# A change to a kernel

A Trainium2 kernel in raw Bass. Each change is traced through the code before it is run; then its result is given, and at the end why.

## The inputs

From the reference program:

~~~python
kernel_name = 'mk_adj_ffn_d2_adj_r2_53ece6'
~~~

The reference program's inputs, by name, type and shape:

~~~text
x: float32 [128, 64, 128]
adj: float32 [128, 64, 64]
L0_gnn_fc_w: float32 [128, 1024]
L0_gnn_fc_b: float32 [1024]
L0_gnn_q_w: float32 [128, 1]
L0_gnn_q_b: float32 [1]
L0_gnn_k_w: float32 [128, 1]
L0_gnn_k_b: float32 [1]
L0_gnn_fp_w: float32 [1024, 128]
L0_gnn_fp_b: float32 [128]
L0_ffn_route_id: int32 [64]
L0_ffn_Wi: float32 [256, 128]
L0_ffn_bi: float32 [256]
L0_ffn_Wr: float32 [2, 16, 256, 256]
L0_ffn_br: float32 [2, 16, 256]
L0_ffn_Ws: float32 [2, 1, 256, 256]
L0_ffn_bs: float32 [2, 1, 256]
L0_ffn_Wo: float32 [128, 256]
L0_ffn_bo: float32 [128]
L1_gnn_W: float32 [128, 128]
L1_gnn_b: float32 [128]
L1_ffn_W_gat: float32 [128, 16]
L1_ffn_att_src: float32 [4, 4]
L1_ffn_att_dst: float32 [4, 4]
L1_ffn_b_gat: float32 [16]
L1_ffn_ln_gamma: float32 [16]
L1_ffn_ln_beta: float32 [16]
L1_ffn_W1: float32 [4, 128, 256]
L1_ffn_b1: float32 [4, 256]
L1_ffn_W2: float32 [4, 256, 128]
L1_ffn_b2: float32 [4, 128]
L1_ffn_edge_index: int32 [2, 524288]
~~~

## The kernel

This version passes the check below. Parts that the changes do not touch are left out, as marked.

~~~python
from contextlib import ExitStack
import concourse.bass as bass
from concourse import mybir
F32 = mybir.dt.float32
BF16 = mybir.dt.bfloat16
I32 = mybir.dt.int32
U32 = mybir.dt.uint32
ALU = mybir.AluOpType
ACT = mybir.ActivationFunctionType
AX = mybir.AxisListType
P = 128
NODES = 8192
HI = NODES // P
EDGES = 524288
EPP = EDGES // P
SEGS = 4
SEG = EPP // SEGS
ROUNDS = 11
SLOTS = 8 * ROUNDS
COLS = SEGS * SLOTS
EPOCHS = -(-SEG // SLOTS)
LIST = EPOCHS * COLS
BATCH = 8
# ... lines 24 to 31 stand in the diff
        def ps(name, shape, dt=F32):
            return ctx.enter_context(nc.psum_tensor("e_" + name, shape, dt))
        def sem(name):
            return ctx.enter_context(nc.semaphore("e_" + name))
        src = sb("src", [P, SEG], I32)
        dst = sb("dst", [P, SEG], I32)
# ... lines 38 to 40 left out
        lo = sb("lo", [P, EPP], BF16)
        hi = sb("hi", [P, EPP], BF16)
        tmp = sb("tmp", [P, SEG], I32)
        counts = sb("counts", [P, SEGS])
# ... lines 45 to 51 left out
        iota_i = sb("iota_i", [P, P], I32)
        iota = sb("iota", [P, P], BF16)
        ident = sb("ident", [P, P], BF16)
# ... lines 55 to 62 stand in the diff
        dec2 = sb("dec2", [P, COLS], I32)
# ... lines 64 to 69 stand in the diff
        hi8 = sb("hi8", [P, 2, BATCH], I32)
        lo8b = sb("lo8b", [P, 2, BATCH], BF16)
        hi8b = sb("hi8b", [P, 2, BATCH], BF16)
        same = sb("same", [P, 2, BATCH, P], BF16)
        loT = sb("loT", [P, 2, BATCH, P])
        hist = sb("hist", [P, 2, HI])
# ... lines 76 to 82 stand in the diff
        ps_loT = ps("ps_loT", [P, BATCH, P], BF16)
        loaded = [sem(f"loaded{s}") for s in range(SEGS)]
# ... lines 85 to 96 stand in the diff
            @block.sync
            def _(sp):
                for s in range(SEGS):
                    if s:
                        sp.wait_ge(decoded, s)
# ... lines 102 to 110 stand in the diff
                nc.gpsimd.iota(edge_steps[:, :], pattern=[[SLOTS, EPOCHS]], base=0, channel_multiplier=0,
                               allow_small_or_imprecise_dtypes=True).then_inc(consts, 1)
                nc.gpsimd.memset(ident[:, :], 0.0).then_inc(consts, 1)
                nc.gpsimd.memset(ident_hi[:, :], 0.0).then_inc(consts, 1)
                nc.gpsimd.memset(later[:, :], 0.0).then_inc(consts, 1)
# ... lines 116 to 127 left out
            def _(dve):
                def link(ins):
                    steps[0] += 1
                    ins.then_inc(chain, 1)
                    dve.wait_ge(chain, steps[0])
                for s in range(SEGS):
# ... lines 134 to 147 left out
                    link(nc.vector.tensor_scalar(mask[:, :], src[:, :], float(NODES - 1), 256.0, ALU.is_lt, ALU.mult))
                    link(nc.vector.tensor_tensor(hi[:, q], tmp[:, :], mask[:, :], ALU.add))
# ... lines 150 to 165 stand in the diff
                link(nc.vector.tensor_reduce(n_epochs_f[:, :], edge_steps[:, :], AX.X, ALU.add))
# ... lines 167 to 190 stand in the diff
            @block.vector
            def _(dve):
                ne = dve.value_load(n_epochs[0:1, 0:1], min_val=1, max_val=EPOCHS)
# ... lines 194 to 216 left out
                    def link(ins):
                        nonlocal k
                        k += 1
                        ins.then_inc(chain2, 1)
                        dve.wait_ge(chain2, ep * N2 + k)
# ... lines 222 to 236 left out
        rows = sem("rows")
# ... lines 238 to 242 left out
        ranked = sem("ranked")
        rchain = sem("rchain")
        lstored = sem("lstored")
        rstored = sem("rstored")
        topped = sem("topped")
        last_steps = sem("last_steps")
# ... lines 249 to 262 stand in the diff
                nc.gpsimd.partition_all_reduce(top_rank[:, 1:2], top_rank[:, 0:1], P,
                                               bass.bass_isa.ReduceOp.max).then_inc(topped, 1)
            @block.tensor
            def _(pe):
                n = pe.value_load(n_epochs[0:1, 1:2], min_val=1, max_val=EPOCHS * BPE // 2)
                nc.tensor.matmul(ps_hist[:, 0:HI], zeros[:, :], zeros[:, 0:HI], start=True, stop=False,
                                 skip_group_check=True).then_inc(hist_up, 1)
# ... lines 270 to 298 left out
            def _(act):
                act.sem_inc(loT_sb, 1)
                n = act.value_load(n_epochs[0:1, 1:2], min_val=1, max_val=EPOCHS * BPE // 2)
                with act.Fori(0, n) as i:
                    for u in (0, 1):
                        g = 2 * i + u
                        act.wait_ge(loT_ps, g + 1)
                        nc.scalar.copy(loT[:, u], ps_loT[:, :, :]).then_inc(loT_sb, 1)
                        for k in range(BATCH):
                            act.wait_ge(hist_up, g * BATCH + k + 1)
                            nc.scalar.copy(hist[:, k % 2], ps_hist[:, 0:HI]).then_inc(hist_sb, 1)
            @block.vector
            def _(dve):
# ... lines 312 to 321 left out
                    def link(ins):
                        nonlocal k
                        k += 1
                        ins.then_inc(dchain, 1)
                        dve.wait_ge(dchain, i * NC + k)
# ... lines 327 to 340 left out
                    def link(ins):
                        nonlocal k
                        k += 1
                        ins.then_inc(rchain, 1)
                        dve.wait_ge(rchain, i * NR + k)
# ... lines 346 to 355 left out
                with dve.Fori(0, n) as i:
                    onehots(i, 0, 0)
# ... lines 358 to 372 stand in the diff
                dve.sem_inc(topped, 1)
# ... lines 374 to 379 left out
TILES = NODES // P
DIM = 128
HEADS = 8
NB = 64
# ... lines 384 to 390 left out
GH = 4
GE = 4
GAT = GH * GE
ROW = GAT + GH
COLS24 = GAT + 2 * GH
def node_layers(nc, w, x_all, hg_all, xT_dram, table):
    with ExitStack() as ctx:
        def sb(name, shape, dt=F32):
            return ctx.enter_context(nc.sbuf_tensor("n_" + name, shape, dt))
        def ps(name, shape, dt=F32):
            return ctx.enter_context(nc.psum_tensor("n_" + name, shape, dt))
        def sem(name):
            return ctx.enter_context(nc.semaphore("n_" + name))
        M = sb("M", [P, HEADS, DIM])
# ... lines 405 to 416 left out
        ones = sb("ones", [1, P])
# ... lines 418 to 424 left out
        A = [ps_all[u][0] for u in (0, 1)]
        Z = [ps_all[u][1] for u in (0, 1)]
        U = [[ps_all[u][2], ps_all[u][3]] for u in (0, 1)]
        wdram = nc.dram_tensor("n_weff", [EXP0, P, WROW], F32).ap()
        with ExitStack() as tctx:
            def tsb(name, shape, dt=F32):
                return tctx.enter_context(nc.sbuf_tensor("s_" + name, shape, dt))
# ... lines 432 to 437 left out
            small = tsb("small", [1, 2 * DIM])
# ... lines 439 to 447 left out
            consts = tsem("consts")
# ... lines 449 to 515 left out
                    def link(ins):
                        k[0] += 1
                        ins.then_inc(chain, 1)
                        dve.wait_ge(chain, k[0])
# ... lines 520 to 554 left out
                def _(pe):
                    pe.wait_ge(folded, 1)
                    for h in range(HEADS):
                        nc.tensor.matmul(A[h // 4][:, (h % 4) * DIM:(h % 4 + 1) * DIM], fcT[:, h], fp[:, h],
                                         start=True, stop=True)
                        nc.tensor.matmul(Z[0][:, 2 * h:2 * h + 2], fcT[:, h], qk[:, 0:2], start=True, stop=True)
                    for h in range(HEADS):
                        nc.tensor.matmul(Z[1][0:1, 0:DIM], fcb[:, h:h + 1], fp[:, h], start=(h == 0),
                                         stop=(h == HEADS - 1))
                    nc.tensor.matmul(Z[1][0:1, DIM:DIM + HEADS], qk[:, 2:3], fcb[:, :], start=True,
                                     stop=True).then_inc(folded, 1)
# ... lines 566 to 586 left out
        prime = sb("prime", [1, 2, TILES], I32)
        VT = sb("VT", [P, 2, P])
        NCH = 42
        S = {n: sem(n) for n in (
            "dve", "init", "consts2", "ve_ready", "rstd_ready", "f_ready", "tr", "fT_ready", "kq", "q_in_sel", "kd_ready",
            "z_ready", "sub", "exp", "attn", "atT_ps", "atT_sb", "U_ps", "UT0", "UT1", "y", "neg", "sig",
            "H1", "h1r", "L1", "h2r", "L2", "h3r", "fo", "w_ready0", "w_ready1", "L2free", "fd", "V", "Vsb",
            "gnn", "carrier", "hg", "hg_sb", "xT0", "xT1", "stored")}
# ... lines 595 to 598 left out
        with nc.Block() as block:
# ... lines 600 to 648 left out
                    def link(ins):
                        nonlocal cnt
                        cnt += 1
                        ins.then_inc(S["dve"], 1)
                        dve.wait_ge(S["dve"], i * NCH + cnt)
# ... lines 654 to 656 left out
                            dve.sem_inc(S["carrier"], 1)
                            link(nc.vector.bn_stats(stats[:, u], xt))
                            dve.sem_inc(S["carrier"], 1)
# ... lines 660 to 773 left out
            def _(pe):
# ... lines 775 to 777 left out
                with pe.Fori(0, TILES // 2) as i:
# ... lines 779 to 797 left out
                        pe.sem_inc(S["carrier"], 1)
# ... lines 799 to 854 left out
                    tr(2, lambda u: (S["f_ready"], 6 * i + 4 + u + 1))
# ... lines 856 to 870 stand in the diff
        def sem(name):
            return ctx.enter_context(nc.semaphore("m_" + name))
        slots = nc.dram_tensor("m_slots", [CAP, ROW], F32).ap()
        Y = nc.dram_tensor("m_Y", [TILES, P, GE * DIM], F32).ap()
        counts = sb("counts", [P, 4], I32)
        m0 = sb("m0", [P, TILES, GH])
        den = sb("den", [P, TILES, GH])
        num = sb("num", [P, TILES, GAT])
        t4 = sb("t4", [P, TILES, GH])
        t4b = sb("t4b", [P, TILES, GH])
# ... lines 881 to 883 left out
        with nc.Block() as block:
            @block.sync
            def _(sp):
                sp.dma_start(counts[:, :], counts_dram).then_inc(cload, 16)
                sp.wait_ge(cload, 16)
        with ExitStack() as c1:
# ... lines 890 to 899 stand in the diff
            b2 = sb1("b2", [1, GE * DIM])
            ones = sb1("ones", [1, P])
# ... lines 902 to 921 stand in the diff
            mx = sb1("mx", [P, GT, GH])
            m1 = sb1("m1", [P, GT, GH])
            sc = sb1("sc", [P, GT, GH])
            prod = sb1("prod", [P, GT * K * GAT])
# ... lines 926 to 935 stand in the diff
            HALF = "(t p k) c -> p t (k c)"
# ... lines 937 to 946 stand in the diff
                        for g in range(GROUPS):
# ... lines 948 to 953 stand in the diff
                            sp.wait_ge(S["ellfree"], ro * GROUPS + g + 1)
                            sp.dma_start(ell[:, u].rearrange("p (t n) -> p t n", t=GT),
                                         sl[:, g * GT:(g + 1) * GT]).then_inc(els[u], 16)
                        sp.wait_ge(S["ellfree"], ro * GROUPS + GROUPS + 2)
                        sp.sem_inc(S["carrier"], 1)
                @block.gpsimd
                def _(pool):
# ... lines 961 to 992 stand in the diff
                    cnt = [0]
                    def link(ins):
                        cnt[0] += 1
                        ins.then_inc(S["dve"], 1)
                        dve.wait_ge(S["dve"], cnt[0])
                    def bt(ap):
                        return ap.unsqueeze(2).to_broadcast([P, TILES, GH])
# ... lines 1000 to 1006 stand in the diff
                    link(nc.vector.tensor_tensor(zc[:, :, :], adst,
                                                 last[:, GAT:ROW].unsqueeze(1).to_broadcast([P, TILES, GH]), ALU.add))
# ... lines 1009 to 1017 left out
                    dve.sem_inc(S["init"], 1)
# ... lines 1019 to 1021 left out
                    for h in range(GH):
                        q = slice(h * GE, (h + 1) * GE)
                        link(nc.vector.tensor_tensor(num[:, :, q], hg_all[:, :, q], t4[:, :, h:h + 1].to_broadcast([P, TILES, GE]), ALU.mult))
                        link(nc.vector.tensor_tensor(prod[:, 0:TILES * GE].rearrange("p (t e) -> p t e", t=TILES),
                                                     last[:, q].unsqueeze(1).to_broadcast([P, TILES, GE]),
# ... lines 1027 to 1064 stand in the diff
                            gk += 1
                            ins.then_inc(S["dvg"], 1)
                            dve.wait_ge(S["dvg"], ro * NG + gk)
                        for g in range(GROUPS):
# ... lines 1069 to 1093 left out
                            dve.sem_inc(S["ellfree"], 1)
                            link(nc.vector.tensor_reduce(part[:, :, :], prod[:, :].rearrange("p (t k f) -> p t f k", t=GT, k=K),
                                                         AX.X, ALU.add))
# ... lines 1097 to 1108 stand in the diff
                            pe.wait_ge(xls[u], 16 * (i + 1))
                            for c in range(GE * 2):
                                pe.wait_ge(S["gelu"], g * 8 + c + 1)
# ... lines 1112 to 1127 stand in the diff
                                     (w2[:, :, :, :].rearrange("p e c o -> p (e c) o"),
                                      w["W2"].rearrange("e (c p) o -> p (e c) o", p=P)),
# ... lines 1130 to 1139 stand in the diff
                    nc.scalar.activation(t4[:, :, :], t4[:, :, :], ACT.Exp).then_inc(S["init"], 1)
                    nc.scalar.activation(t4b[:, :, :], t4b[:, :, :], ACT.Exp).then_inc(S["init"], 1)
                    act.wait_ge(S["wl"], 64)
                    def groups(i, more):
                        for u in (0, 1):
                            g = 2 * i + u
                            for c in range(GE * 2):
# ... lines 1147 to 1149 left out
                                nc.scalar.activation(hh[:, c], ps1[c % 4][:, :], ACT.Gelu, bias=b1[:, c:c + 1]).then_inc(S["gelu"], 1)
                            if more:
                                act.dma_start(xg[:, u], xT_dram[:, bass.ds((g + 2) * MG, MG)]).then_inc(xls[u], 16)
# ... lines 1153 to 1160 stand in the diff
                    with act.Fori(0, pairs - 1) as i:
                        groups(i, True)
                    groups(pairs - 1, False)
                    for t in range(4):
                        act.wait_ge(yst[t], 16 * (NODES // MG) + 16)
                    nr = act.value_load(counts[0:1, 2:3], min_val=1, max_val=EDGES // K)
                    with act.Fori(0, nr) as ro:
                        for g in range(GROUPS):
                            act.wait_ge(S["ex_in"], ro * GROUPS + g + 1)
                            nc.scalar.activation(sc[:, :, :], sc[:, :, :], ACT.Exp)
                            nc.scalar.activation(zk[:, :], zk[:, :], ACT.Exp).then_inc(S["ex_out"], 1)
        with ExitStack() as c2:
            def sb2(name, shape, dt=F32):
                return c2.enter_context(nc.sbuf_tensor("m2_" + name, shape, dt))
# ... lines 1175 to 1193 left out
            with nc.Block() as block:
                @block.sync
                def _(sp):
                    for dst, src in ((bg, w["b_gat"]), (gam, w["gamma"]), (bet, w["beta"])):
                        sp.dma_start(dst[:, :], src.partition_broadcast(P)).then_inc(S2["ld"], 16)
                    with sp.Fori(0, TILES // NY) as i:
                        for t in range(NY):
                            sp.wait_ge(S2["yfree"], i * NY + t + 1)
                            sp.sem_inc(S2["carrier"], 1)
                            sp.dma_start(yl[:, t], Y[bass.ds(i * NY + t, 1)].squeeze(0)).then_inc(ys[t], 16)
                    for t in range(NY):
                        sp.wait_ge(ys[t], 16 * (TILES // NY))
                @block.gpsimd
                def _(pool):
                    nc.gpsimd.memset(hf[:, :], -0.5).then_inc(S2["pw"], 1)
                    pool.wait_ge(S2["pw"], 2)
                    nc.gpsimd.tensor_tensor(r2[:, :], r1[:, :], hf[:, :], ALU.pow).then_inc(S2["pwd"], 1)
                @block.scalar
                def _(act):
                    act.wait_ge(S2["ex"], 1)
                    nc.scalar.activation(g4[:, :, :], g4[:, :, :], ACT.Exp).then_inc(S2["exd"], 1)
                    with act.Fori(0, TILES // OG) as i:
                        act.wait_ge(S2["comb"], OG * i + OG)
                        act.dma_start(xo[:, bass.ds(i * OG, OG)], x_all[:, bass.ds(i * OG, OG)]).then_inc(S2["stored"], 16)
                    act.wait_ge(S2["stored"], 16 * (TILES // OG))
                @block.vector
                def _(dve):
                    cnt = [0]
                    def link(ins):
                        cnt[0] += 1
                        ins.then_inc(S2["dve"], 1)
                        dve.wait_ge(S2["dve"], cnt[0])
# ... lines 1226 to 1267 left out
                    with dve.Fori(0, TILES // NY) as i:
                        for t in range(NY):
                            dve.wait_ge(ys[t], 16 * (i + 1))
                            xt = x_all[:, bass.ds(i * NY + t, 1), :].squeeze(1)
                            for e in range(GE):
                                gs = g4[:, bass.ds(i * NY + t, 1), e:e + 1].squeeze(1)
                                ins = nc.vector.scalar_tensor_tensor(out=xt, in0=yl[:, t, e * DIM:(e + 1) * DIM], scalar=gs,
# ... lines 1275 to 1279 left out
                            dve.sem_inc(S2["yfree"], 1)
_ARGS = ("x", "adj", "adjT", "fcT", "fp", "fcbT", "q_w", "k_w", "q_b", "k_b", "fp_b", "WiT", "biT", "WoT", "bo", "gWT",
         "gb", "Wgat", "att_src", "att_dst", "route", "WsT", "bsT", "WrT", "brT", "b_gat", "gamma", "beta", "W1", "b1T",
# ... lines 1283 to 1298 stand in the diff
    from concourse.bass_utils import run_bass_kernel_spmd
    g = {k: np.asarray(v) for k, v in inputs.items()}
# ... lines 1301 to 1334 left out
~~~

## The check

Each version is built for the chip and then run in the instruction-level simulator with its race detector on. The run must end, and the outputs must be finite and agree with the reference within bounds. A version can fail by a data race, a semaphore race, a deadlock, NaN or inf, wrong values, a read of memory that it has not written, or a refusal by the build. The simulator fills memory that was never written with NaN and refuses most reads of bytes that still belong to an earlier tile. The race detector takes semaphore waits and drains, with what follows from them, as order. Queue order serves between TensorE's matmuls and transposes, except in the row-tile case below; on another engine it does not order a compute instruction's write after an earlier compute instruction's read, whatever the distance. It also counts as data races, when nothing orders them, two engines on one PSUM bank and 32-partition quadrant, reads included; two matmuls from different row tiles of one tiling mode into one bank and quadrant; and two Pool instructions in which different Q7 cores both read or both write the same 16 partitions, the cores being counted from each operand's start partition. A wait on an engine's compute instruction covers its earlier compute instructions. Most reads of SBUF or PSUM bytes last written under another tensor's name are refused, padding included.

## Change 1, to the kernel above

~~~diff
--- before.py
+++ after.py
@@ -24,8 +24,9 @@
 BPE = COLS // BATCH
 HB = 16
 TAG = 0x20000000
+K = 16
 SB = 13
-def sort_edges(nc, edge_index, n_clamped, lists, counts_out):
+def sort_edges(nc, edge_index, hist_keys, lists, counts_out):
     with ExitStack() as ctx:
         def sb(name, shape, dt=F32):
             return ctx.enter_context(nc.sbuf_tensor("e_" + name, shape, dt))
@@ -55,8 +56,8 @@
         ident_hi = sb("ident_hi", [P, P], BF16)
         later = sb("later", [P, P], BF16)
         zeros = sb("zeros", [P, P], BF16)
-        oh_lo = sb("oh_lo", [P, 2, HB, P], BF16)
-        oh_hi = sb("oh_hi", [P, 2, HB, HI], BF16)
+        oh_lo = sb("oh_lo", [P, 2, BATCH, P], BF16)
+        oh_hi = sb("oh_hi", [P, 2, BATCH, HI], BF16)
         picked = sb("picked", [P, COLS])
         picked_i = picked[:, :].bitcast(I32)
         dec = sb("dec", [P, COLS], I32)
@@ -64,6 +65,7 @@
         node_d = sb("node_d", [P, LIST])
         node_s = sb("node_s", [P, LIST], I32)
         rank = sb("rank", [P, LIST])
+        slotf = sb("slotf", [P, LIST])
         d8 = sb("d8", [P, 2, BATCH])
         d8i = sb("d8i", [P, 2, BATCH], I32)
         lo8 = sb("lo8", [P, 2, BATCH], I32)
@@ -76,7 +78,6 @@
         before = sb("before", [P, 2, BATCH])
         inside = sb("inside", [P, 2, BATCH])
         masked = sb("masked", [P, 2, BATCH, HI])
-        clamped = sb("clamped", [P, HI])
         ps_hist = ps("ps_hist", [P, 512])
         ps_row = ps("ps_row", [P, 2, BATCH, P])
         ps_base = ps("ps_base", [P, 2, BATCH, HI])
@@ -85,12 +86,8 @@
         consts = sem("consts")
         decoded = sem("decoded")
         chain = sem("chain")
-        made = sem("onehots_made")
-        free = sem("onehots_free")
-        hdone = sem("clamped_hist_done")
         counted = sem("counted")
         maxed = sem("maxed")
-        ready = sem("epochs_ready")
         stored = sem("stored")
         steps = [0]
         with nc.Block() as block:
@@ -102,9 +99,10 @@
                     e = edge_index.rearrange("two (p e) -> two p e", p=P)
                     sp.dma_start(src[:, :], e[0, :, s * SEG:(s + 1) * SEG]).then_inc(loaded[s], 16)
                     sp.dma_start(dst[:, :], e[1, :, s * SEG:(s + 1) * SEG]).then_inc(loaded[s], 16)
-                sp.wait_ge(ready, 2)
-                sp.dma_start(n_clamped, clamped[:, :]).then_inc(stored, 16)
-                sp.wait_ge(stored, 16)
+                sp.wait_ge(decoded, SEGS)
+                sp.dma_start(hist_keys[0], lo[:, :]).then_inc(stored, 16)
+                sp.dma_start(hist_keys[1], hi[:, :]).then_inc(stored, 16)
+                sp.wait_ge(stored, 32)
             @block.gpsimd
             def _(pool):
                 nc.gpsimd.iota(iota_i[:, :], pattern=[[1, P]], base=0, channel_multiplier=0).then_inc(consts, 1)
@@ -150,16 +148,6 @@
                     dve.sem_inc(decoded, 1)
                 dve.sem_inc(counted, 1)
                 dve.wait_ge(consts, 11)
-                with dve.Fori(0, EPP // HB // 2) as i:
-                    for u in (0, 1):
-                        q = bass.ds((2 * i + u) * HB, HB)
-                        dve.wait_ge(free, 2 * i + u + 1)
-                        nc.vector.tensor_tensor(oh_lo[:, u], lo[:, q].unsqueeze(2).to_broadcast([P, HB, P]),
-                                                iota[:, :].unsqueeze(1).to_broadcast([P, HB, P]),
-                                                ALU.is_equal).then_inc(made, 1)
-                        nc.vector.tensor_tensor(oh_hi[:, u], hi[:, q].unsqueeze(2).to_broadcast([P, HB, HI]),
-                                                iota[:, 0:HI].unsqueeze(1).to_broadcast([P, HB, HI]),
-                                                ALU.is_equal).then_inc(made, 1)
                 dve.wait_ge(maxed, 1)
                 link(nc.vector.tensor_reduce(top[:, :], countmax[:, :], AX.X, ALU.max))
                 link(nc.vector.tensor_scalar(edge_steps[:, :], edge_steps[:, :], top[:, 0:1], None, ALU.is_lt))
@@ -167,24 +155,6 @@
                 link(nc.vector.tensor_scalar(n_epochs_f[:, :], n_epochs_f[:, :], 1.0, None, ALU.max))
                 link(nc.vector.tensor_copy(n_epochs[:, 0:1], n_epochs_f[:, :]))
                 link(nc.vector.tensor_scalar(n_epochs[:, 1:2], n_epochs_f[:, :], float(BPE // 2), None, ALU.mult))
-                dve.sem_inc(ready, 1)
-                dve.wait_ge(hdone, 1)
-                nc.vector.tensor_copy(clamped[:, :], ps_hist[:, 0:HI]).then_inc(ready, 1)
-            @block.tensor
-            def _(pe):
-                pe.sem_inc(free, 2)
-                pe.wait_ge(consts, 11)
-                nc.tensor.matmul(ps_hist[:, 0:HI], zeros[:, :], zeros[:, 0:HI], start=True, stop=False,
-                                 skip_group_check=True)
-                with pe.Fori(0, EPP // HB // 2) as i:
-                    for u in (0, 1):
-                        pe.wait_ge(made, 2 * (2 * i + u + 1))
-                        for k in range(HB):
-                            mm = nc.tensor.matmul(ps_hist[:, 0:HI], oh_lo[:, u, k], oh_hi[:, u, k], start=False,
-                                                  stop=False, skip_group_check=True)
-                        mm.then_inc(free, 1)
-                nc.tensor.matmul(ps_hist[:, 0:HI], zeros[:, :], zeros[:, 0:HI], start=False, stop=True,
-                                 skip_group_check=True).then_inc(hdone, 1)
         carrier = sem("carrier")
         chain2 = sem("chain2")
         with nc.Block() as block:
@@ -249,14 +219,14 @@
         with nc.Block() as block:
             @block.sync
             def _(sp):
-                sp.dma_start(lists[0], node_d[:, :]).then_inc(lstored, 16)
                 sp.dma_start(lists[1], node_s[:, :].bitcast(F32)).then_inc(lstored, 16)
                 sp.wait_ge(ranked, 1)
                 sp.dma_start(lists[2], rank[:, :]).then_inc(rstored, 16)
+                sp.dma_start(lists[0], slotf[:, :]).then_inc(rstored, 16)
                 sp.wait_ge(ranked, 2)
                 sp.dma_start(counts_out, n_epochs[:, :]).then_inc(rstored, 16)
-                sp.wait_ge(lstored, 32)
-                sp.wait_ge(rstored, 32)
+                sp.wait_ge(lstored, 16)
+                sp.wait_ge(rstored, 48)
             @block.gpsimd
             def _(pool):
                 pool.wait_ge(topped, 1)
@@ -358,15 +328,15 @@
                     onehots(i, 1, 1)
                     ranks(i, 0)
                     ranks(i, 1)
-                dve.sem_inc(ranked, 1)
                 valid = node_d
                 seq = [0]
                 def link(ins):
                     seq[0] += 1
                     ins.then_inc(last_steps, 1)
                     dve.wait_ge(last_steps, seq[0])
-                dve.wait_ge(lstored, 32)
-                dve.wait_ge(ranked, 1)
+                link(nc.vector.scalar_tensor_tensor(out=slotf[:, :], in0=node_d[:, :], scalar=float(K), in1=rank[:, :],
+                                                    op0=ALU.mult, op1=ALU.add))
+                dve.sem_inc(ranked, 1)
                 link(nc.vector.tensor_scalar(valid[:, :], node_d[:, :], float(NODES), None, ALU.is_lt))
                 link(nc.vector.tensor_tensor(valid[:, :], valid[:, :], rank[:, :], ALU.mult))
                 link(nc.vector.tensor_reduce(top_rank[:, 0:1], valid[:, :], AX.X, ALU.max))
@@ -856,15 +826,15 @@
                     for u in (0, 1):
                         pe.wait_ge(S["fT_ready"], 6 * i + 4 + u + 1)
                         nc.tensor.matmul(A[u][:, 0:COLS24], fT[:, u], w24[:, :], start=True, stop=True).then_inc(S["hg"], 1)
-K = 16
 CAP = NODES * K
 OUTSIDE = float(4 * CAP)
 EMPTY = -1e30
 GT = 8
 GROUPS = TILES // GT
+NBUF = 4
 MG = 512
 GAT_SLOPE = 0.2
-def edge_and_expert_layers(nc, w, x_all, hg_all, xT_dram, table, n_clamped, lists, counts_dram, out):
+def edge_and_expert_layers(nc, w, x_all, hg_all, xT_dram, table, hist_keys, lists, counts_dram, out):
     with ExitStack() as ctx:
         def sb(name, shape, dt=F32):
             return ctx.enter_context(nc.sbuf_tensor("m_" + name, shape, dt))
@@ -890,10 +860,21 @@
             def sb1(name, shape, dt=F32):
                 return c1.enter_context(nc.sbuf_tensor("m1_" + name, shape, dt))
             ps1 = [c1.enter_context(nc.psum_tensor(f"m1_p{k}", [P, 512], F32)) for k in range(4)]
-            ps2 = [c1.enter_context(nc.psum_tensor(f"m1_q{k}", [P, 512], F32)) for k in range(4)]
-            node_d = sb1("node_d", [P, LIST])
-            node_s = sb1("node_s", [P, LIST])
-            rank = sb1("rank", [P, LIST])
+            ps2 = [c1.enter_context(nc.psum_tensor(f"m1_q{k}", [P, 512], F32)) for k in range(2)]
+            ps_hist = c1.enter_context(nc.psum_tensor("m1_hist", [P, 512], F32))
+            slotf = sb1("slotf", [P, COLS])
+            node_s = sb1("node_s", [P, COLS])
+            rank = sb1("rank", [P, COLS])
+            ok = sb1("ok", [P, COLS])
+            ok2 = sb1("ok2", [P, COLS])
+            slot_i = sb1("slot_i", [P, COLS], I32)
+            lo = sb1("lo", [P, EPP], BF16)
+            hi = sb1("hi", [P, EPP], BF16)
+            bins_i = sb1("bins_i", [P, P, HB], I32)
+            bins = sb1("bins", [P, P, HB], BF16)
+            oh_lo = sb1("oh_lo", [P, 2, P, HB], BF16)
+            oh_hi = sb1("oh_hi", [P, 2, HI, HB], BF16)
+            zeros = sb1("zeros", [P, P], BF16)
             w1 = sb1("w1", [P, GE, HID])
             b1 = sb1("b1", [P, GE * 2])
             w2 = sb1("w2", [P, GE, 2, DIM])
@@ -902,20 +883,15 @@
             xg = sb1("xg", [P, 2, MG])
             hh = sb1("hh", [P, GE * 2, MG])
             yb = sb1("yb", [P, 4, GE * DIM])
-            prime = sb1("prime", [1, 6, 4], I32)
+            prime = sb1("prime", [1, 4 + NBUF, 4], I32)
             fill = sb1("fill", [P, K, ROW])
             nclamp = sb1("nclamp", [P, TILES])
             last = sb1("last", [P, ROW])
             has = sb1("has", [P, TILES])
-            rel = sb1("rel", [P, 2, 8])
-            in1 = sb1("in1", [P, 2, 8])
-            ok = sb1("ok", [P, 2, 8])
-            big = sb1("big", [P, 2, 8])
-            slot = sb1("slot", [P, 2, 8])
-            round0 = sb1("round0", [P, 1])
-            src8 = sb1("src8", [P, 2, 8], I32)
-            slot8 = sb1("slot8", [P, 2, 8], I32)
-            rows = sb1("rows", [P, 2, 8, ROW])
+            round_lo = sb1("round_lo", [P, 1])
+            src8 = sb1("src8", [P, NBUF, 8], I32)
+            slot8 = sb1("slot8", [P, NBUF, 8], I32)
+            rows = sb1("rows", [P, NBUF, 8, ROW])
             ell = sb1("ell", [P, 2, GT * K * ROW])
             zk = sb1("zk", [P, GT * K * GH])
             zl = sb1("zl", [P, GT * K * GH])
@@ -926,10 +902,10 @@
             part = sb1("part", [P, GT, GAT])
             S = {n: c1.enter_context(nc.semaphore("m1_" + n)) for n in (
                 "wl", "small", "consts", "xl0", "xl1", "xfree", "l1", "gelu", "l2", "ysb", "yst0", "yst1", "yst2", "yst3",
-                "filled", "idx", "idx_dma", "gat0", "gat1", "sca0", "sca1", "scattered", "ell0", "ell1", "ellfree", "round_done",
+                "filled", "keys", "lists", "lists_free", "pool", "pidx", "gat0", "gat1", "gat2", "gat3", "sca0", "sca1", "sca2", "sca3", "scattered", "made", "free", "hist", "ell0", "ell1", "ellfree", "round_done",
                 "dve", "dvc", "dvg", "carrier", "ex_in", "ex_out", "init", "epochs")}
-            gat = [S["gat0"], S["gat1"]]
-            sca = [S["sca0"], S["sca1"]]
+            gat = [S[f"gat{u}"] for u in range(NBUF)]
+            sca = [S[f"sca{u}"] for u in range(NBUF)]
             els = [S["ell0"], S["ell1"]]
             xls = [S["xl0"], S["xl1"]]
             yst = [S[f"yst{t}"] for t in range(4)]
@@ -937,10 +913,11 @@
             with nc.Block() as block:
                 @block.sync
                 def _(sp):
-                    for dst, src in ((node_d[:, :], lists[0]), (node_s[:, :], lists[1]), (rank[:, :], lists[2]),
-                                     (nclamp[:, :], n_clamped), (last[:, :], table[NODES - 1].partition_broadcast(P))):
-                        sp.dma_start(dst, src).then_inc(S["small"], 16)
+                    for dst, src in ((lo[:, :], hist_keys[0]), (hi[:, :], hist_keys[1])):
+                        sp.dma_start(dst, src).then_inc(S["keys"], 16)
+                    sp.dma_start(last[:, :], table[NODES - 1].partition_broadcast(P)).then_inc(S["small"], 16)
                     nr = sp.value_load(counts[0:1, 2:3], min_val=1, max_val=EDGES // K)
+                    ne = sp.value_load(counts[0:1, 0:1], min_val=1, max_val=EPOCHS)
                     sp.wait_ge(S["consts"], 3)
                     sl = slots.rearrange(HALF, p=P, k=K)
                     with sp.Fori(0, nr) as ro:
@@ -948,6 +925,11 @@
                             sp.dma_start(sl[:, g * GT:(g + 1) * GT],
                                          fill[:, :, :].rearrange("p k c -> p (k c)").unsqueeze(1).to_broadcast([P, GT, K * ROW])
                                          ).then_inc(S["filled"], 16)
+                        with sp.Fori(0, ne) as ep:
+                            sp.wait_ge(S["lists_free"], ro * ne + ep + 1)
+                            sp.sem_inc(S["carrier"], 1)
+                            for dst, src in ((slotf, lists[0]), (node_s, lists[1]), (rank, lists[2])):
+                                sp.dma_start(dst[:, :], src[:, bass.ds(ep * COLS, COLS)]).then_inc(S["lists"], 16)
                         sp.wait_ge(S["scattered"], ro + 1)
                         for g in range(GROUPS):
                             u = g % 2
@@ -961,32 +943,79 @@
                     nc.gpsimd.memset(ones[:, :], 1.0).then_inc(S["consts"], 1)
                     nc.gpsimd.memset(fill[:, :, 0:GAT], 0.0).then_inc(S["consts"], 1)
                     nc.gpsimd.memset(fill[:, :, GAT:ROW], EMPTY).then_inc(S["consts"], 1)
+                    nc.gpsimd.memset(zeros[:, :], 0.0).then_inc(S["consts"], 1)
+                    nc.gpsimd.iota(bins_i[:, :, :], pattern=[[1, P], [0, HB]], base=0,
+                                   channel_multiplier=0).then_inc(S["consts"], 1)
+                    nc.gpsimd.memset(round_lo[:, :], 0.0).then_inc(S["consts"], 1)
+                    pool.sem_inc(S["lists_free"], 1)
                     nr = pool.value_load(counts[0:1, 2:3], min_val=1, max_val=EDGES // K)
-                    nit = pool.value_load(counts[0:1, 1:2], min_val=1, max_val=LIST // 16)
-                    for u in (0, 1):
-                        pool.dma_start(prime[:, u], counts_dram[0:1, :]).then_inc(sca[u], 16)
+                    ne = pool.value_load(counts[0:1, 0:1], min_val=1, max_val=EPOCHS)
+                    IT = COLS // 8 // NBUF
+                    NPE = 9
+                    NPR = 1
+                    first = sca[0].num
+                    def gathers(u):
+                        for k in range(8):
+                            nc.gpsimd.indirect_dma_start(
+                                out=rows[:, u, k], out_offset=None, in_=table,
+                                in_offset=bass.IndirectOffsetOnAxis(ap=src8[:, u, k:k + 1].bitcast(U32), axis=0)
+                            ).then_inc(gat[u], 16)
+                    def scatters(u):
+                        for k in range(8):
+                            nc.gpsimd.indirect_dma_start(
+                                out=slots, out_offset=bass.IndirectOffsetOnAxis(ap=slot8[:, u, k:k + 1].bitcast(U32), axis=0),
+                                in_=rows[:, u, k], in_offset=None, bounds_check=CAP - 1, oob_is_err=False
+                            ).then_inc(sca[u], 16)
+                    pool.wait_ge(S["consts"], 6)
                     with pool.Fori(0, nr) as ro:
-                        pool.wait_ge(S["filled"], (ro + 1) * 16 * GROUPS)
-                        with pool.Fori(ro * nit, ro * nit + nit) as it:
-                            for u in (0, 1):
-                                pool.wait_ge(S["idx"], 2 * it + u + 1)
-                                pool.wait_ge(sca[u], 128 * it + 16)
+                        with pool.Fori(0, ne) as ep:
+                            q = ro * ne + ep
+                            k = 0
+                            def link(ins):
+                                nonlocal k
+                                k += 1
+                                ins.then_inc(S["pool"], 1)
+                                pool.wait_ge(S["pool"], q * NPE + ro + k)
+                            for u in range(NBUF):
+                                pool.dma_start(prime[:, u], counts_dram[0:1, :]).then_inc(sca[u], 16)
+                            pool.wait_ge(S["lists"], 48 * (q + 1))
+                            g_ts, g_tt = nc.gpsimd.tensor_scalar, nc.gpsimd.tensor_tensor
+                            link(g_ts(rank[:, :], rank[:, :], round_lo[:, 0:1], None, ALU.subtract))
+                            link(g_ts(ok[:, :], rank[:, :], 0.0, None, ALU.is_ge))
+                            link(g_ts(ok2[:, :], rank[:, :], float(K), None, ALU.is_lt))
+                            link(g_tt(ok[:, :], ok[:, :], ok2[:, :], ALU.mult))
+                            link(g_ts(slotf[:, :], slotf[:, :], round_lo[:, 0:1], None, ALU.subtract))
+                            link(g_tt(slotf[:, :], slotf[:, :], ok[:, :], ALU.mult))
+                            link(g_ts(ok[:, :], ok[:, :], -OUTSIDE, OUTSIDE, ALU.mult, ALU.add))
+                            link(g_tt(slotf[:, :], slotf[:, :], ok[:, :], ALU.add))
+                            link(nc.gpsimd.tensor_copy(slot_i[:, :], slotf[:, :]))
+                            assert k == NPE
+                            pool.wait_ge(S["filled"], (ro + 1) * 16 * GROUPS)
+                            with pool.Fori(0, IT) as it:
+                                for u in range(NBUF):
+                                    pool.wait_ge(sca[u], 128 * it + 16)
+                                    c8 = bass.ds((it * NBUF + u) * 8, 8)
+                                    pool.sem_inc(S["carrier"], 1)
+                                    nc.gpsimd.tensor_copy(src8[:, u], node_s[:, c8].bitcast(I32)).then_inc(S["pidx"], 1)
+                                    nc.gpsimd.tensor_copy(slot8[:, u], slot_i[:, c8]).then_inc(S["pidx"], 1)
+                                    pool.wait_ge(S["pidx"], (q * IT + it) * 2 * NBUF + 2 * u + 2)
+                                    pool.sem_inc(S["carrier"], 1)
+                                    gathers(u)
+                                    if u:
+                                        pool.wait_ge(gat[u - 1], 128 * it + 128)
+                                        pool.sem_inc(S["carrier"], 1)
+                                        scatters(u - 1)
+                                pool.wait_ge(gat[NBUF - 1], 128 * it + 128)
                                 pool.sem_inc(S["carrier"], 1)
-                                for k in range(8):
-                                    nc.gpsimd.indirect_dma_start(
-                                        out=rows[:, u, k], out_offset=None, in_=table,
-                                        in_offset=bass.IndirectOffsetOnAxis(ap=src8[:, u, k:k + 1].bitcast(U32), axis=0)
-                                    ).then_inc(gat[u], 16)
-                            for u in (0, 1):
-                                pool.wait_ge(gat[u], 128 * it + 128)
-                                pool.sem_inc(S["carrier"], 1)
-                                for k in range(8):
-                                    nc.gpsimd.indirect_dma_start(
-                                        out=slots, out_offset=bass.IndirectOffsetOnAxis(ap=slot8[:, u, k:k + 1].bitcast(U32), axis=0),
-                                        in_=rows[:, u, k], in_offset=None, bounds_check=CAP - 1, oob_is_err=False
-                                    ).then_inc(sca[u], 16)
-                        for u in (0, 1):
-                            pool.wait_ge(sca[u], (ro * nit + nit) * 128 + 16)
+                                scatters(NBUF - 1)
+                            for u in range(NBUF):
+                                pool.wait_ge(sca[u], 128 * IT + 16)
+                            pool.sem_inc(S["carrier"], 1)
+                            pool.dma_reset(range(gat[0].num, gat[0].num + 2 * NBUF))
+                            pool.sem_clear(range(gat[0].num, gat[0].num + 2 * NBUF))
+                            pool.sem_inc(S["lists_free"], 1)
+                        nc.gpsimd.tensor_scalar(round_lo[:, :], round_lo[:, :], float(K), None, ALU.add).then_inc(S["pool"], 1)
+                        pool.wait_ge(S["pool"], (ro * ne + ne) * NPE + ro + 1)
                         pool.sem_inc(S["scattered"], 1)
                 @block.vector
                 def _(dve):
@@ -1000,7 +1029,20 @@
                     def lrelu(dst, src):
                         return nc.vector.scalar_tensor_tensor(out=dst, in0=src, scalar=GAT_SLOPE, in1=src,
                                                               op0=ALU.mult, op1=ALU.max)
-                    dve.wait_ge(S["small"], 16 * 5)
+                    dve.wait_ge(S["consts"], 6)
+                    link(nc.vector.tensor_copy(bins[:, :, :], bins_i[:, :, :]))
+                    dve.wait_ge(S["keys"], 32)
+                    with dve.Fori(0, EPP // HB // 2) as i:
+                        for u in (0, 1):
+                            c = bass.ds((2 * i + u) * HB, HB)
+                            dve.wait_ge(S["free"], 2 * i + u + 1)
+                            nc.vector.tensor_tensor(oh_lo[:, u], lo[:, c].unsqueeze(1).to_broadcast([P, P, HB]),
+                                                    bins[:, :, :], ALU.is_equal).then_inc(S["made"], 1)
+                            nc.vector.tensor_tensor(oh_hi[:, u], hi[:, c].unsqueeze(1).to_broadcast([P, HI, HB]),
+                                                    bins[:, 0:HI, :], ALU.is_equal).then_inc(S["made"], 1)
+                    dve.wait_ge(S["hist"], 1)
+                    link(nc.vector.tensor_copy(nclamp[:, :], ps_hist[:, 0:HI]))
+                    dve.wait_ge(S["small"], 16)
                     zc = t4b
                     link(nc.vector.tensor_tensor(t4[:, :, :], asrc, adst, ALU.add))
                     link(lrelu(t4[:, :, :], t4[:, :, :]))
@@ -1027,38 +1069,10 @@
                                                      zc[:, :, h:h + 1].to_broadcast([P, TILES, GE]), ALU.mult))
                         link(nc.vector.tensor_tensor(num[:, :, q], num[:, :, q],
                                                      prod[:, 0:TILES * GE].rearrange("p (t e) -> p t e", t=TILES), ALU.add))
-                    link(nc.vector.memset(round0[:, :], 0.0))
                     nr = dve.value_load(counts[0:1, 2:3], min_val=1, max_val=EDGES // K)
-                    nit = dve.value_load(counts[0:1, 1:2], min_val=1, max_val=LIST // 16)
-                    base = cnt[0]
                     dve.sem_inc(S["ellfree"], 2)
-                    NG = 14 * GROUPS + 1
-                    NI = 18
+                    NG = 14 * GROUPS
                     with dve.Fori(0, nr) as ro:
-                        with dve.Fori(0, nit) as it:
-                            itt = ro * nit + it
-                            k = 0
-                            def link(ins):
-                                nonlocal k
-                                k += 1
-                                ins.then_inc(S["dvc"], 1)
-                                dve.wait_ge(S["dvc"], itt * NI + k)
-                            for u in (0, 1):
-                                q = bass.ds((2 * it + u) * 8, 8)
-                                dve.wait_ge(sca[u], 128 * itt + 16)
-                                link(nc.vector.tensor_copy(src8[:, u], node_s[:, q].bitcast(I32)))
-                                link(nc.vector.tensor_scalar(rel[:, u], rank[:, q], round0[:, 0:1], None, ALU.subtract))
-                                link(nc.vector.tensor_scalar(in1[:, u], rel[:, u], float(K), None, ALU.is_lt))
-                                link(nc.vector.scalar_tensor_tensor(out=ok[:, u], in0=rel[:, u], scalar=0.0, in1=in1[:, u],
-                                                                    op0=ALU.is_ge, op1=ALU.mult))
-                                link(nc.vector.scalar_tensor_tensor(out=slot[:, u], in0=node_d[:, q], scalar=float(K),
-                                                                    in1=rel[:, u], op0=ALU.mult, op1=ALU.add))
-                                link(nc.vector.tensor_scalar(big[:, u], ok[:, u], 1.0, -OUTSIDE, ALU.subtract, ALU.mult))
-                                link(nc.vector.tensor_tensor(slot[:, u], slot[:, u], ok[:, u], ALU.mult))
-                                link(nc.vector.tensor_tensor(slot[:, u], slot[:, u], big[:, u], ALU.add))
-                                link(nc.vector.tensor_copy(slot8[:, u], slot[:, u]))
-                                dve.sem_inc(S["idx"], 1)
-                            assert k == NI
                         gk = 0
                         def link(ins):
                             nonlocal gk
@@ -1097,12 +1111,22 @@
                             n4 = num[:, gt].rearrange("p t (h e) -> p t h e", h=GH)
                             link(nc.vector.tensor_tensor(n4, n4, sc[:, :, :].unsqueeze(3).to_broadcast([P, GT, GH, GE]), ALU.mult))
                             link(nc.vector.tensor_tensor(num[:, gt], num[:, gt], part[:, :, :], ALU.add))
-                        link(nc.vector.tensor_scalar(round0[:, :], round0[:, :], float(K), None, ALU.add))
                         assert gk == NG, gk
                 @block.tensor
                 def _(pe):
-                    pe.wait_ge(S["consts"], 3)
+                    pe.sem_inc(S["free"], 2)
+                    pe.wait_ge(S["consts"], 6)
+                    nc.tensor.matmul(ps_hist[:, 0:HI], zeros[:, :], zeros[:, 0:HI], start=True, stop=False,
+                                     skip_group_check=True)
                     pe.wait_ge(S["wl"], 64)
+                    HPG = EPP // HB // (NODES // MG)
+                    def hist_batch(g, n):
+                        u = n % 2
+                        pe.wait_ge(S["made"], 2 * (g * HPG + n + 1))
+                        for c in range(HB):
+                            mm = nc.tensor.matmul(ps_hist[:, 0:HI], oh_lo[:, u, :, c], oh_hi[:, u, :, c], start=False,
+                                                  stop=False, skip_group_check=True)
+                        mm.then_inc(S["free"], 1)
                     with pe.Fori(0, NODES // MG // 2) as i:
                         for u in (0, 1):
                             g = 2 * i + u
@@ -1112,16 +1136,21 @@
                                 mm = nc.tensor.matmul(ps1[c % 4][:, :], w1[:, c // 2, (c % 2) * P:(c % 2 + 1) * P], xg[:, u],
                                                       start=True, stop=True)
                                 mm.then_inc(S["l1"], 1)
+                                hist_batch(g, c)
                             pe.wait_ge(S["gelu"], g * 8 + 8 + 4)
                             for t in range(4):
                                 pe.wait_ge(S["ysb"], g * 4 + t + 1)
                                 for e in range(GE):
-                                    nc.tensor.matmul(ps2[t][:, e * DIM:(e + 1) * DIM], ones[:, :],
+                                    nc.tensor.matmul(ps2[t % 2][:, e * DIM:(e + 1) * DIM], ones[:, :],
                                                      b2[:, e * DIM:(e + 1) * DIM], start=True, stop=False)
                                     for c in (0, 1):
-                                        mm = nc.tensor.matmul(ps2[t][:, e * DIM:(e + 1) * DIM], hh[:, 2 * e + c, t * P:(t + 1) * P],
+                                        mm = nc.tensor.matmul(ps2[t % 2][:, e * DIM:(e + 1) * DIM], hh[:, 2 * e + c, t * P:(t + 1) * P],
                                                               w2[:, e, c], start=False, stop=(c == 1))
                                 mm.then_inc(S["l2"], 1)
+                                hist_batch(g, 8 + 2 * t)
+                                hist_batch(g, 9 + 2 * t)
+                    nc.tensor.matmul(ps_hist[:, 0:HI], zeros[:, :], zeros[:, 0:HI], start=False, stop=True,
+                                     skip_group_check=True).then_inc(S["hist"], 1)
                 @block.scalar
                 def _(act):
                     for dst, src in ((w1[:, :, :], w["W1"].rearrange("e d h -> d e h")), (b1[:, :], w["b1T"]),
@@ -1130,10 +1159,10 @@
                                      (b2[:, :], w["b2"].rearrange("e o -> (e o)").unsqueeze(0))):
                         act.dma_start(dst, src).then_inc(S["wl"], 16)
                     for t in range(4):
-                        act.dma_start(prime[:, 2 + t], counts_dram[0:1, :]).then_inc(yst[t], 16)
+                        act.dma_start(prime[:, NBUF + t], counts_dram[0:1, :]).then_inc(yst[t], 16)
                     act.sem_inc(S["gelu"], 4)
                     act.sem_inc(S["l2"], 4)
-                    act.sem_inc(S["ysb"], 4)
+                    act.sem_inc(S["ysb"], 2)
                     for u in (0, 1):
                         act.dma_start(xg[:, u], xT_dram[:, u * MG:(u + 1) * MG]).then_inc(xls[u], 16)
                     act.wait_ge(S["init"], 1)
@@ -1153,8 +1182,8 @@
                             for t in range(4):
                                 act.wait_ge(S["l2"], g * 4 + t + 5)
                                 act.wait_ge(yst[t], 16 * g + 16)
-                                nc.scalar.copy(yb[:, t], ps2[t][:, :]).then_inc(S["ysb"], 1)
-                                act.wait_ge(S["ysb"], g * 4 + t + 5)
+                                nc.scalar.copy(yb[:, t], ps2[t % 2][:, :]).then_inc(S["ysb"], 1)
+                                act.wait_ge(S["ysb"], g * 4 + t + 3)
                                 act.dma_start(Y[bass.ds(g * 4 + t, 1)].squeeze(0) if more else Y[g * 4 + t],
                                               yb[:, t]).then_inc(yst[t], 16)
                     pairs = NODES // MG // 2
@@ -1283,16 +1312,16 @@
          "W2", "b2", "edges")
 def program(nc, w, out):
     lists = nc.dram_tensor("edge_lists", [3, P, LIST], F32).ap()
-    n_clamped = nc.dram_tensor("clamped_counts", [P, TILES], F32).ap()
+    hist_keys = nc.dram_tensor("hist_keys", [2, P, EPP], BF16).ap()
     counts = nc.dram_tensor("loop_counts", [P, 4], I32).ap()
     xT = nc.dram_tensor("features_T", [P, NODES], F32).ap()
     table = nc.dram_tensor("gat_table", [NODES, ROW], F32).ap()
-    sort_edges(nc, w["edges"], n_clamped, lists, counts)
+    sort_edges(nc, w["edges"], hist_keys, lists, counts)
     with ExitStack() as ctx:
         x_all = ctx.enter_context(nc.sbuf_tensor("x_all", [P, TILES, DIM], F32))
         hg_all = ctx.enter_context(nc.sbuf_tensor("hg_all", [P, TILES, COLS24], F32))
         node_layers(nc, w, x_all, hg_all, xT, table)
-        edge_and_expert_layers(nc, w, x_all, hg_all, xT, table, n_clamped, lists, counts, out)
+        edge_and_expert_layers(nc, w, x_all, hg_all, xT, table, hist_keys, lists, counts, out)
 def kernel(**inputs):
     import numpy as np
     import concourse.bacc as bacc
~~~

### Trace

1. Hunks in order.
   - `K = 16` moves up; `sort_edges` takes `hist_keys`.
   - `oh_lo`/`oh_hi` shrink from HB to BATCH; `slotf [P, LIST]` is added; `clamped`, `made`, `free`, `hdone`, `ready` go.
   - SP stores `lo`, `hi` to `hist_keys` after `decoded`.
   - The DVE one-hot loop and the PE histogram leave the first block.
   - `lists[0]` becomes `slotf`, with new `lstored`/`rstored` totals.
   - Constants: `NBUF = 4`.
   - Expert block: `ps2` has 2 banks, `ps_hist` 1; list buffers are per epoch; histogram buffers are new; the semaphore list changes.
   - SP loads keys, and lists per epoch.
   - Pool computes slots, gathers, scatters and clears semaphores.
   - DVE builds one-hots and waits on `hist`; its index loop goes.
   - PE interleaves `hist_batch`.
   - ACT: `prime` index, `ysb` start 2, `ps2[t % 2]`.
   - `program` allocates `hist_keys`.

2. Key store. `sp.wait_ge(decoded, SEGS)` follows four `dve.sem_inc(decoded, 1)`. The printed write `link(nc.vector.tensor_tensor(hi[:, q], ...))` waits for completion before that increment; the writes of `lo` are in left-out lines. `stored` reaches 32 for two DMAs. `hi` can hold 63 + 256 = 319, rounded in BF16, still no bin below 64. This closes on the printed part.

3. `slotf`. Does `valid` overwrite `node_d` too early? The linked `scalar_tensor_tensor` finishes reading `node_d` before `valid` is written, and `lists[0]` no longer reads `node_d`. `rank` must be complete before `ranked` becomes 1: the old code stored `rank` on that increment alone and was free of races. `lstored` gets 16 and `rstored` 3 × 16 = 48, as waited. Values near 8192·16 are exact in fp32. Closed.

4. Space in the expert block. Three lists of 16,896 bytes per partition leave, 50,688. Added: six of 1,408 (8,448), `lo`/`hi` 16,384, `bins_i` 8,192, `bins` 4,096, `oh_lo` 8,192, `oh_hi` 4,096, `zeros` 256, and 1,280 more for `rows`. The net is a few hundred bytes, so growth is small. PSUM banks are 4 + 2 + 1 = 7 of the 8 that the Trainium skill's PSUM page gives.

5. `ps2` on two banks. For n = 4g + t, PE waits `ysb >= n + 1` with 2 preset: n = 0 and 1 pass, n = 2 needs copy 0, n = 63 needs copy 61. ACT waits `l2 >= n + 5` with 4 preset, then `ysb >= n + 3`, which is its own copy n. Reuse is covered.

6. One-hot exchange. EPP/HB = 256 batches, HPG = 256/16 = 16. DVE batch m waits `free >= m + 1` with 2 preset, so batch 2 needs PE batch 0 and batch 255 needs 253. PE waits `made >= 2(16g + n + 1)`: 2 first, 512 last. Buffer `n % 2` agrees with DVE's `u`. The counts agree.

7. Pool counts. IT = 352/8/4 = 11. `sca[u]` is 16 from `prime`, then 128 per trip, ending at 128·11 + 16 = 1424, which is waited for before `sem_clear`. `gat[u]` ends at 1408, also waited for. The eight semaphores are declared next to each other, and only Pool waits on them now. NPE = 9 matches nine links; `pidx` rises 8 per trip and its wait for u = 3 is 8 more than the trip's base. `lists_free` starts at 1 and rises once per epoch, fitting `ro * ne + ep + 1`. These close.

8. The histogram has moved, so where does its consumer stand? On DVE the order is: one-hot loop, `dve.wait_ge(S["hist"], 1)`, the copy into `nclamp`, `dve.wait_ge(S["small"], 16)`, the `t4` computations, and later `dve.sem_inc(S["init"], 1)`. So can `hist` rise before `init`?

9. `hist` is incremented only by PE's closing zero matmul, after `pe.Fori(0, NODES // MG // 2)`, that is after all 16 groups. Run group 0: `pe.wait_ge(S["gelu"], g * 8 + c + 1)`. ACT presets `gelu` with `act.sem_inc(S["gelu"], 4)`. Trips c = 0, 1, 2, 3 need 1, 2, 3, 4 and pass, each with its `hist_batch`. Trip c = 4 needs 5, hence one real Gelu from ACT.

10. ACT's order: weight DMAs, `prime` DMAs, presets of `gelu`, `l2`, `ysb`, two `xg` loads, then `act.wait_ge(S["init"], 1)`. After that come the Exp calls on `t4` and `t4b`, `act.wait_ge(S["wl"], 64)`, and only then `groups`, where each Gelu carries `.then_inc(S["gelu"], 1)`. The first Gelu thus cannot start until `init` is 1.

11. Could something else raise `init`? ACT's Exp increments stand behind the wait itself. The printed SP, Pool and PE bodies never name `init`. DVE's `sem_inc` comes after the `hist` wait, and the left-out lines 1009 to 1017 also stand after it. Nothing printed before the `hist` wait raises it. The semaphore belongs to this block's fresh set and has no preset.

12. The state reached: PE in group 0 at c = 4 with `gelu` = 4; ACT at `init` = 0. PE has completed batches 0 to 3, so `free` = 2 + 4 = 6. DVE passes batches 0 to 5 and stops at batch 6, needing 7. Even with more one-hots it would stop at `hist`. PE needs ACT, ACT needs DVE, and DVE needs PE. In the old order the histogram ended in the first block and DVE reached `init` with no dependence on the expert loop, so this cycle is new.

13. Does anything fail sooner? Space is within bounds, the BF16 one-hot operands sit in SBUF, and Pool touches no PSUM. The new histogram exchange is ordered up to the stall, and Pool's scatters are counted. No earlier race, unwritten read or refusal follows from the printed lines.

14. Forecast: the cycle in steps 8 to 12 does not depend on timing, since every schedule reaches group 0, c = 4 with `init` at 0. The run should stop with DVE, PE and ACT waiting on each other, before any wrong value can reach an output.

Verdict before the run: it deadlocks (chance of passing: 3 in 100).

### Result

The version deadlocked.

~~~text
DeadlockException: Deadlock detected!
simulate(): machine quiescent with 11 timeline(s) still parked — deadlock:
  Core 0: DVE waits for PE, PE waits for ACT, ACT waits for DVE.
  The program has branches, so an instruction said to be still to come may never run.
  Core 0: DVE is stuck at I-4933 (FusedRegOps, just before kernel.py:1039): m1_free (Sem216) is 6 and must be >= 7. PE I-3209 (Matmult, kernel.py:1127) adds 1 on each pass of its loop, and PE is stuck in that loop at I-3288; 31 more instructions would add to it.
  Core 0: PE is stuck at I-3288 (Matmult, kernel.py:1136): m1_gelu (Sem193) is 4 and must be >= 5. ACT I-4097 (Activation, kernel.py:1179) would add 1, but comes 7 instructions after I-4077, where ACT is stuck; 31 more instructions would add to it.
  Core 0: ACT is stuck at I-4077 (Activation, kernel.py:1169): m1_init (Sem228) is 0 and must be >= 1. DVE I-2606 (EventSemaphore, just before kernel.py:1062) would add 1, but comes 25 instructions after I-4933, where DVE is stuck; 2 more instructions would add to it.
  Core 0: SP is stuck at I-2086 (DMACopy, kernel.py:937): m1_ellfree (Sem220) is 0 and must be >= 1. DVE I-2644 (SeqAssert, kernel.py:1072) would add 2, but comes 42 instructions after I-4933, where DVE is stuck; 8 more instructions would add to 
~~~

## Trying a fix

Step 12 found this cycle: `m1_free` 6 under 7 on DVE, `m1_gelu` 4 under 5 on PE, `m1_init` 0 under 1 on ACT. The SP part, `m1_ellfree` 0, is cut off. The repair can free the Gelus from `init`, wherever left-out lines read `nclamp`.

~~~diff
--- before.py
+++ after.py
@@ -1166,7 +1166,4 @@
                     for u in (0, 1):
                         act.dma_start(xg[:, u], xT_dram[:, u * MG:(u + 1) * MG]).then_inc(xls[u], 16)
-                    act.wait_ge(S["init"], 1)
-                    nc.scalar.activation(t4[:, :, :], t4[:, :, :], ACT.Exp).then_inc(S["init"], 1)
-                    nc.scalar.activation(t4b[:, :, :], t4b[:, :, :], ACT.Exp).then_inc(S["init"], 1)
                     act.wait_ge(S["wl"], 64)
                     def groups(i, more):
@@ -1191,4 +1188,7 @@
                         groups(i, True)
                     groups(pairs - 1, False)
+                    act.wait_ge(S["init"], 1)
+                    nc.scalar.activation(t4[:, :, :], t4[:, :, :], ACT.Exp).then_inc(S["init"], 1)
+                    nc.scalar.activation(t4b[:, :, :], t4b[:, :, :], ACT.Exp).then_inc(S["init"], 1)
                     for t in range(4):
                         act.wait_ge(yst[t], 16 * (NODES // MG) + 16)
~~~

ACT now serves all 16 groups without `init`, so PE reaches the closing matmul, `hist` rises, and DVE goes on to raise `init`. ACT then runs both Exps before the round loop, where it first waits for `ex_in`. The counts on `init` and the order around `t4` and `t4b` stay as they were. The risk left is a fault in the later rounds, or in left-out lines, that the deadlock hid; the printed counts there agree. Chance of passing: 85 in 100.

The patched version passed the check.

The run confirms that expert layers, histogram and rounds end with agreeing outputs; the patched version was not run on a chip. The patch cures the fault. No other printed wait closes such a cycle, and only the place of these three lines in ACT's order had to change.

## Why change 1 failed

The deciding rule comes from the code: waits can all be met only if no increment that one of them needs stands behind itself in a chain of other waits. Before the change the histogram ended in the first block, so DVE reached `init` without the expert loop. A chip would hang too, since the Trainium skill's page on debugging hangs names an unsatisfiable set of semaphore waits as a cause.

The trace in hindsight. The forecast was right. Steps 8 to 12 decided it, and the message confirms step 12's `free` = 6 and stop at batch 6.

Step 4 is false at "The net is a few hundred bytes". The removals are 50,688 for the lists, 320 for five `[P, 2, 8]` buffers and 4 for `round0`, 51,012 in all. The additions are 8,448 + 16,384 + 8,192 + 4,096 + 8,192 + 4,096 + 256 + 4 + 1,280 + 128 for `src8`/`slot8` + 32 for `prime`, 51,108. The net is 96 bytes per partition, before any padding.

Step 2 rested partly on left-out writes of `lo`, and step 11 on the printed lines for other sources of `init`; the message supports the latter. Step 7's Pool counts were run in part before the stall: SP stands at the `ell` load (kernel.py:937), behind its wait on `scattered`, so Pool had finished the slot work of round 0. The patched version ran the rest and passed.

To carry over. When a producer is interleaved into another engine's loop, follow its final signal through the consumer to whatever that consumer releases, and check that no engine feeding the loop waits for that release first.
